# A change to a kernel

A Trainium2 kernel in Tile for eight cores. Each change is traced through the code before it is run; then its result is given, and at the end why.

## The inputs

From the reference program:

~~~python
kernel_name = 'mk_audio_tower_d1_tok_audfeat2048_r4_64c16b'
~~~

The reference program's inputs, by name, type and shape, before any split over the cores:

~~~text
x: bfloat16 [64, 96, 512]
L0_attn_Wq: bfloat16 [2048, 512]
L0_attn_Wk: bfloat16 [512, 512]
L0_attn_Wv: bfloat16 [512, 512]
L0_attn_Wo: bfloat16 [512, 2048]
L0_attn_qn_w: bfloat16 [128]
L0_attn_kn_w: bfloat16 [128]
L0_ffn_w1: bfloat16 [1408, 512]
L0_ffn_w2: bfloat16 [1408, 512]
L0_ffn_w3: bfloat16 [512, 1408]
~~~

## The kernel

This version passes the check below.

~~~python
import numpy as np
import concourse.tile as tile
from concourse import mybir
F32 = mybir.dt.float32
BF = mybir.dt.bfloat16
F16 = mybir.dt.float16
I32 = mybir.dt.int32
AF = mybir.ActivationFunctionType
OP = mybir.AluOpType
AX = mybir.AxisListType
GRP = [list(range(8))]
R8 = ("core_a", "core_b", "hbm")
def input_shard_spec():
    return {
        "x": (R8, None, None),
        "L0_attn_Wq": (R8, None),
        "L0_attn_Wk": (("core_a", "core_b"), "hbm"),
        "L0_attn_Wv": (R8, None),
        "L0_attn_Wo": (None, R8),
        "L0_ffn_w1": ("hbm", ("core_a", "core_b")),
        "L0_ffn_w2": ("hbm", ("core_a", "core_b")),
        "L0_ffn_w3": (R8, None),
    }
def _rope_tab():
    inv = 1.0 / 10000.0 ** (np.arange(0, 128, 2, dtype=np.float32) / 128)
    f = (np.arange(32, dtype=np.float32)[None, :] * inv[:, None]).astype(np.float32)
    c, s = np.cos(f), np.sin(f)
    m = np.zeros((128, 32, 2), np.float32)
    m[0:64, :, 0], m[0:64, :, 1] = c, s
    m[64:128, :, 0], m[64:128, :, 1] = -s, c
    return m
FL = {
    "ab1": "D", "ab2": "A", "cx00": "D", "cx01": "A", "cx02": "A", "cx03": "A", "cx10": "A", "cx11": "A", "cx12": "D",
    "cx13": "A", "dk0": "P", "dk1": "D", "kr0": "D", "kr1": "D", "mf0": "A", "mf1": "A", "mf2": "D", "my00": "A",
    "my01": "A", "my10": "A", "my11": "A", "pb0": "D", "pb1": "D", "prk0": "A", "prk1": "A", "pt0": "D", "pt1": "A",
    "qa0": "D", "qa1": "D", "qa2": "D", "qb0": "P", "qb1": "P", "qb2": "D", "qc0": "D", "qc1": "P", "qc2": "D",
    "qr00": "D", "qr01": "D", "qr02": "A", "qr03": "A", "qr04": "A", "qr05": "D", "qr10": "A", "qr11": "A", "qr12": "A",
    "qr13": "A", "qr14": "A", "qr15": "A", "sc0": "P", "sc1": "D", "u00": "A", "u01": "A", "u02": "A", "u03": "A",
    "u04": "A", "u10": "A", "u11": "D", "u12": "A", "u13": "A", "u14": "A", "vv0": "D", "vv1": "A",
}
def kernel(tc, ins, outs):
    import ml_dtypes
    nc = tc.nc
    bf = ml_dtypes.bfloat16
    rope_d = nc.inline_tensor(_rope_tab().reshape(128, 64).astype(np.float16), name="ropec")
    ident_np = np.zeros((128, 256), np.float32)
    ident_np[:, 0:128] = np.eye(128)
    ident_np[:, 128:256] = 2 * np.eye(128)
    ident_d = nc.inline_tensor(ident_np.astype(bf), name="identc")
    mk = np.zeros((32, 640), np.float32)
    for t in range(32):
        mk[t, t:128:32] = 1.0
        for r in range(16):
            mk[t, 128 + 32 * r + t + 1 : 128 + 32 * r + 32] = -3.0e38
    mask_d = nc.inline_tensor(mk.astype(bf), name="maskc")
    bo = np.zeros((128, 4), np.float32)
    for b in range(4):
        bo[32 * b : 32 * b + 32, b] = 1.0
    bo_d = nc.inline_tensor(bo.astype(bf), name="blkones")
    x = ins["x"]
    out = outs[0]
    from contextlib import ExitStack
    with ExitStack() as es:
        cp = es.enter_context(tc.sbuf_pool(name="cp", bufs=1))
        wk = es.enter_context(tc.sbuf_pool(name="wk", bufs=2))
        psS = es.enter_context(tc.psum_pool(name="psS", bufs=2))
        psG = es.enter_context(tc.psum_pool(name="psG", bufs=2))
        def bigps(name, dt=F32, n=512):
            return psS.tile([128, 2, n], dt, name=name, tag="S")
        def psA(shape, name, dt=F32):
            return psG.tile(shape, dt, name=name, tag="GA")
        def psB(shape, name, dt=F32):
            return psG.tile(shape, dt, name=name, tag="GB")
        PS = (psA, psB)
        wu = cp.tile([128, 1], F32, name="wu")
        nc.vector.memset(wu[:], 0.0)
        wu2 = cp.tile([128, 1], F32, name="wu2")
        nc.scalar.activation(wu2[:], wu[:], AF.Exp)
        ident = cp.tile([128, 2, 128], BF, name="ident")
        mask = cp.tile([32, 640], BF, name="mask")
        bones = cp.tile([128, 4], BF, name="bones")
        rtab = cp.tile([128, 32, 2], F16, name="rtab")
        rdiag = cp.tile([128, 64], F16, name="rdiag")
        rope = cp.tile([128, 32, 2, 64], F16, name="rope")
        ropev = rope[:].rearrange("p t a f -> p t (a f)")
        ones = cp.tile([128, 128], BF, name="ones")
        nc.vector.memset(ones[:], 1.0)
        onesf = cp.tile([128, 128], F32, name="onesf")
        nc.vector.memset(onesf[:], 1.0)
        om = cp.tile([128, 128], BF, name="om")
        nc.vector.memset(om[:], 1.0 / 512)
        nhalf = cp.tile([128, 16], F32, name="nhalf")
        nc.vector.memset(nhalf[:], -0.5)
        vT = cp.tile([128, 4, 8, 33], BF, name="vT")
        nc.vector.memset(vT[:, :, :, 32:33], 1.0)
        pg = cp.tile([128, 4], F32, name="pg")
        nc.vector.memset(pg[:], 0.0)
        xt = cp.tile([128, 2, 3, 512], BF, name="xt")
        xq, xk, xv = xt[:, :, 0, :], xt[:, :, 1, :], xt[:, :, 2, :]
        wqn = cp.tile([128, 2, 512], BF, name="wqn", tag="wq")
        wkn = cp.tile([128, 256], BF, name="wkn")
        wvn = cp.tile([64, 512], BF, name="wvn")
        w12n = cp.tile([88, 2, 8, 128], BF, name="w12n")
        won = cp.tile([128, 4, 256], BF, name="won", tag="wo")
        nw = cp.tile([128, 2], BF, name="nw")
        def ldx(b, eng):
            g, i = divmod(b, 4)
            eng.dma_start(out=xt[32 * i : 32 * i + 32, g], in_=x[b].rearrange("(w c) t -> c w t", w=3))
        ldx(0, nc.sync)
        ldx(1, nc.scalar)
        for b in range(2, 8):
            ldx(b, nc.sync)
        nc.scalar.dma_start(out=wqn[:], in_=ins["L0_attn_Wq"].rearrange("(a p) f -> p a f", p=128))
        nc.scalar.dma_start(out=ident[:], in_=ident_d[:, :].rearrange("p (a f) -> p a f", a=2))
        nc.scalar.dma_start(out=wkn[:], in_=ins["L0_attn_Wk"][:, :])
        nc.scalar.dma_start(out=wvn[:], in_=ins["L0_attn_Wv"][:, :])
        nc.sync.dma_start(out=bones[:], in_=bo_d[:, :])
        nc.sync.dma_start(out=won[:], in_=ins["L0_attn_Wo"].rearrange("(a p) f -> p a f", p=128))
        nc.sync.dma_start(out=rtab[:], in_=rope_d[:, :].rearrange("p (t a) -> p t a", a=2))
        nc.sync.dma_start(out=nw[:, 0:1], in_=ins["L0_attn_qn_w"].rearrange("(p o) -> p o", o=1))
        nc.sync.dma_start(out=nw[:, 1:2], in_=ins["L0_attn_kn_w"].rearrange("(p o) -> p o", o=1))
        nc.sync.dma_start(out=mask[:], in_=mask_d[:, :])
        I = ident[:, 0, :]
        I2 = ident[:, 1, :]
        Ih = cp.tile([128, 128], F16, name="Ih")
        nw1 = cp.tile([128, 2], F32, name="nw1")
        mA = cp.tile([128, 1536], BF, name="mA", tag="mA")
        eA = cp.tile([128, 8, 1536], BF, name="eA")
        mG = cp.tile([128, 4], F32, name="mG")
        eG = cp.tile([128, 8, 4], F32, name="eG")
        mO = cp.tile([128, 2, 512], BF, name="mO")
        eO = cp.tile([128, 8, 2, 512], BF, name="eO")
        mF1 = cp.tile([128, 704], BF, name="mF1")
        eF = [cp.tile([128, 8, 704], BF, name=f"eF{w}") for w in range(2)]
        e3 = cp.tile([128, 8, 11, 64], BF, name="e3")
        my = [[cp.tile([128, 256], BF, name=f"my{g}{h}") for h in range(2)] for g in range(2)]
        ey = [[cp.tile([128, 8, 256], BF, name=f"ey{g}{h}") for h in range(2)] for g in range(2)]
        gam = cp.tile([128, 4], F32, name="gam")
        thr = cp.tile([128, 2, 4], F32, name="thr")
        cc = es.enter_context(
            tc.collective(
                replica_groups=GRP,
                shared_outs=[eA[:], eG[:], eO[:], eF[0][:], eF[1][:], e3[:], *[t[:] for r in ey for t in r]],
                sems=13,
            )
        )
        S = cc.sems
        def bcast(e, m, sem, pat):
            inc = cc.remote_dma_broadcast_einops(e[:], m[:], remote_sem=sem, repeat=pat)
            cc.wait_inc(sem, inc, acquire=[e[:]])
        SC = float(1.0 / np.sqrt(32.0))
        hT = [cp.tile([128, 4, 128], BF, name=f"hT{g}") for g in range(2)]
        y1 = [cp.tile([128, 4, 128], F16, name=f"y1{g}") for g in range(2)]
        vv = [cp.tile([128, 4, 128], F16, name=f"v{g}") for g in range(2)]
        uq = [cp.tile([128, 80, 32], BF, name="uqA"), None]
        sq = [cp.tile([128, 80, 32], BF, name="sqA"), None]
        h2 = [cp.tile([128, 4, 128], BF, name=f"h2{g}") for g in range(2)]
        y2 = [cp.tile([128, 4, 128], F16, name=f"y2{g}") for g in range(2)]
        def warm(n, ps=psA):
            pw = ps([128, 512], "pw") if ps is not None else bigps("pw")[:, 0, :]
            for _ in range(4 * n):
                nc.tensor.matmul(pw[:, 0:128], ones[:], ones[:, 0:128], start=True, stop=True)
        def q_prep():
            pt = psB([128, 4, 256], "ptq", BF)
            for d in range(4):
                for a in range(2):
                    nc.tensor.transpose(pt[:, d, a * 128 : (a + 1) * 128], wqn[:, a, d * 128 : (d + 1) * 128], I)
            nc.vector.tensor_copy(mA[:, 0:1024], pt[:].rearrange("p d f -> p (d f)"))
        def kv_prep():
            pt = psB([128, 512], "ptk", BF)
            for d in range(2):
                nc.tensor.transpose(pt[:, d * 128 : (d + 1) * 128], wkn[:, d * 128 : (d + 1) * 128], I)
            for d in range(4):
                nc.tensor.transpose(pt[:, 256 + d * 64 : 256 + (d + 1) * 64], wvn[:, d * 128 : (d + 1) * 128], I[0:64, 0:64])
            nc.vector.tensor_copy(mA[:, 1024:1536], pt[:])
            bcast(eA, mA, S[0], "R p f -> S p R f")
            w3n = cp.tile([64, 1408], BF, name="w3n", tag="wq")
            nc.vector.memset(w12n[0:1, 0, 0, 0:1], 0.0)
            nc.vector.memset(w12n[0:1, 1, 0, 0:1], 0.0)
            nc.vector.memset(w3n[0:1, 0:1], 0.0)
            nc.sync.dma_start(out=w12n[:, 0], in_=ins["L0_ffn_w1"].rearrange("(a p) f -> p a f", p=88))
            nc.sync.dma_start(out=w12n[:, 1], in_=ins["L0_ffn_w2"].rearrange("(a p) f -> p a f", p=88))
            nc.sync.dma_start(out=w3n[:], in_=ins["L0_ffn_w3"][:, :])
            return w3n
        def rope_build():
            nc.vector.tensor_tensor(rdiag[:], ident[:, 0, 0:64], ident[:, 0, 64:128], OP.add)
            for c in range(4):
                sl = slice(8 * c, 8 * c + 8)
                nc.gpsimd.tensor_tensor(
                    rope[:, sl],
                    rdiag[:].unsqueeze(1).unsqueeze(1).to_broadcast([128, 8, 2, 64]),
                    rtab[:, sl].unsqueeze(3).to_broadcast([128, 8, 2, 64]),
                    OP.mult,
                )
        def wo_prep():
            pt = psB([128, 2, 512], "pto", BF)
            for i in range(2):
                for a in range(4):
                    nc.tensor.transpose(pt[:, i, a * 128 : (a + 1) * 128], won[:, a, i * 128 : (i + 1) * 128], I)
            nc.vector.tensor_copy(mO[:], pt[:])
            bcast(eO, mO, S[2], "R p d f -> S p R d f")
        def vtrans(g):
            pt = psB([128, 4, 128], f"ptv{g}", BF)
            for sb in range(4):
                nc.tensor.transpose(pt[:, sb, :], xv[:, g, sb * 128 : (sb + 1) * 128], I)
            nc.vector.tensor_copy(vT[:, :, 4 * g : 4 * g + 4, 0:32], pt[:].rearrange("p s (b c) -> p s b c", b=4))
        mb = cp.tile([128, 2], BF, name="mb")
        fl = cp.tile([1, 1], I32, name="fl")
        def bound():
            sx = []
            for g in range(2):
                sx.append(wk.tile([128, 2, 512], BF, name="sx", tag="qt", bufs=2))
                nc.vector.tensor_tensor(sx[g][:], xt[:, g, 0:2, :], xt[:, g, 0:2, :], OP.mult)
                yield
            pn = psA([128, 2, 2, 16], "pn")
            for g in range(2):
                for w in range(2):
                    for tb in range(4):
                        nc.tensor.matmul(pn[:, w, g, 4 * tb : 4 * tb + 4], sx[g][:, w, tb * 128 : (tb + 1) * 128], bones[:], start=True, stop=True)
            nc.vector.tensor_reduce(mb[:], pn[:].rearrange("p w g f -> p w (g f)"), AX.X, OP.max)
            yield
            pm = psA([1, 2, 128], "pmb")
            for w in range(2):
                nc.tensor.matmul(pm[:, w, :], mb[:, w : w + 1], I, start=True, stop=True)
            m2 = cp.tile([1, 2], F32, name="m2")
            nc.vector.tensor_reduce(m2[:], pm[:], AX.X, OP.max)
            m3_ = cp.tile([1, 1], F32, name="m3_")
            nc.vector.tensor_tensor(m3_[:], m2[:, 0:1], m2[:, 1:2], OP.mult)
            nc.vector.tensor_scalar(fl[:], m3_[:], 50000.0, None, OP.is_le)
            yield
        pTs, pos = {}, {}
        def s_tile(n):
            pr, sb = divmod(n, 4)
            g, i0 = divmod(2 * pr, 4)
            if sb == 0:
                pTs[pr] = wk.tile([128, 4, 2, 512], BF, name="pT")
            p = bigps("s2")
            for j in range(2):
                sl = slice(32 * (i0 + j), 32 * (i0 + j) + 32)
                nc.tensor.matmul(p[:, j, :], xk[sl, g, sb * 128 : (sb + 1) * 128], xq[sl, g, :], start=True, stop=True)
            nc.scalar.activation(pTs[pr][:, sb], p[:], AF.Exp, scale=SC)
        def pv(n):
            pr, sb = divmod(n, 4)
            g, i0 = divmod(2 * pr, 4)
            if sb == 0:
                pos[pr] = psB([128, 2, 4, 33], "po")
            po, pT = pos[pr], pTs[pr]
            for j in range(2):
                for tb in range(4):
                    first = sb == 0 and j == 0 and tb == 0
                    nc.tensor.matmul(po[:, j, tb, :], pT[:, sb, j, tb * 128 : (tb + 1) * 128], vT[:, sb, 2 * pr + j, :], start=first, stop=(sb == 3), skip_group_check=True)
            if sb == 3:
                rc = wk.tile([128, 2, 4, 1], F32, name="rc")
                nc.vector.reciprocal(rc[:], po[:, :, :, 32:33])
                for j in range(2):
                    i = i0 + j
                    nc.vector.tensor_tensor(hT[g][:, :, 32 * i : 32 * i + 32], po[:, j, :, 0:32], rc[:, j].to_broadcast([128, 4, 32]), OP.mult)
        def tok_slow(b, big=False):
            g, i = divmod(b, 4)
            qs, ks = xq[32 * i : 32 * i + 32, g, :], xk[32 * i : 32 * i + 32, g, :]
            mx = wk.tile([128, 4], F32, name="mx", bufs=1)
            for tb in range(4):
                p = bigps("s1")[:, 0, :] if big else psA([128, 512], "s1")[:]
                nc.tensor.matmul(p, qs[:, tb * 128 : (tb + 1) * 128], ks, start=True, stop=True)
                nc.vector.tensor_reduce(mx[:, tb : tb + 1], p, AX.X, OP.max, negate=True)
            dg = wk.tile([128, 4, 128], BF, name="dg", bufs=1)
            for tb in range(4):
                nc.vector.tensor_scalar(dg[:, tb, :], I, mx[:, tb : tb + 1], None, OP.mult)
            pT = wk.tile([128, 4, 512], BF, name="pTs", tag="ctx", bufs=1)
            for sb in range(4):
                p = bigps("s3")[:, 0, :] if big else psA([128, 512], "s3")[:]
                nc.tensor.matmul(p, ks[:, sb * 128 : (sb + 1) * 128], qs, start=True, stop=False)
                nc.tensor.matmul(p, ones[:], dg[:].rearrange("p a f -> p (a f)"), start=False, stop=True)
                nc.scalar.activation(pT[:, sb, :], p, AF.Exp, scale=SC)
            po = bigps("pos")[:, 0, 0:132].rearrange("p (a f) -> p a f", a=4) if big else psB([128, 4, 33], "pos")[:]
            for tb in range(4):
                for sb in range(4):
                    nc.tensor.matmul(po[:, tb, :], pT[:, sb, tb * 128 : (tb + 1) * 128], vT[:, sb, b, :], start=(sb == 0), stop=(sb == 3))
            rc = wk.tile([128, 4, 1], F32, name="rcs", bufs=1)
            nc.vector.reciprocal(rc[:], po[:, :, 32:33])
            nc.vector.tensor_tensor(hT[g][:, :, 32 * i : 32 * i + 32], po[:, :, 0:32], rc[:].to_broadcast([128, 4, 32]), OP.mult)
        def ev(key, o, i, scale=None):
            if FL[key] == "A":
                if scale is None:
                    nc.scalar.copy(o, i)
                else:
                    nc.scalar.activation(o, i, AF.Copy, scale=scale)
            elif scale is None:
                nc.vector.tensor_copy(o, i)
            else:
                nc.vector.tensor_scalar(o, i, scale, None, OP.mult)
        def el(key):
            return nc.gpsimd if FL[key] == "P" else nc.vector
        def layernorm(g, src, y):
            ps = PS[g]
            pm = ps([128, 128], "pm")
            for d in range(4):
                nc.tensor.matmul(pm[:], om[:], src[:, d, :], start=(d == 0), stop=(d == 3))
            yield
            xc = wk.tile([128, 4, 128], BF, name="xc")
            nc.vector.tensor_tensor(xc[:], src[:], pm[:].unsqueeze(1).to_broadcast([128, 4, 128]), OP.subtract)
            yield
            s2 = wk.tile([128, 4, 128], BF, name="s2q")
            nc.vector.tensor_tensor(s2[:], xc[:], xc[:], OP.mult)
            yield
            pv_ = ps([128, 1], "pv")
            for d in range(4):
                nc.tensor.matmul(pv_[:], s2[:, d, :], om[:, 0:1], start=(d == 0), stop=(d == 3))
            yield
            va = wk.tile([128, 1], F32, name="va")
            nc.vector.tensor_scalar(va[:], pv_[:], 1e-5, None, OP.add)
            rs = wk.tile([128, 1], F32, name="rs")
            nc.gpsimd.tensor_tensor(rs[:], va[:], nhalf[:, 0:1], OP.pow)
            yield
            dg = wk.tile([128, 128], BF, name="dgl")
            nc.vector.tensor_scalar(dg[:], I, rs[:], None, OP.mult)
            yield
            pb = ps([128, 128], "pbl")
            nc.tensor.matmul(pb[:], ones[:], dg[:], start=True, stop=True)
            yield
            nc.vector.tensor_tensor(y[:], xc[:], pb[:].unsqueeze(1).to_broadcast([128, 4, 128]), OP.mult)
            yield
        krs, rqs = {}, {}
        def qkv(g):
            ps = PS[g]
            y = y1[g]
            if g == 1:
                uq[1] = wk.tile([128, 80, 32], BF, name="uqB", tag="pT")
                sq[1] = wk.tile([128, 80, 32], BF, name="sqB", tag="pT")
            u, s2 = uq[g], sq[g]
            st = {}
            def kchain(n):
                if n == 0:
                    pss = bigps("pssk")
                    for kg in range(4):
                        nc.tensor.matmul(pss[:, 0, kg : kg + 1], s2[:, 64 + 4 * kg : 68 + 4 * kg, :], ones[:, 0:1], start=True, stop=True)
                    yield
                    ss = wk.tile([128, 4], F32, name="ssk")
                    nc.vector.tensor_scalar(ss[:], pss[:, 0, 0:4], 1.0 / 128, 1e-6, OP.mult, OP.add)
                    rk = wk.tile([128, 4], F32, name="rk")
                    nc.gpsimd.tensor_tensor(rk[:], ss[:], nhalf[:, 0:4], OP.pow)
                    st["rk"] = rk
                    yield
                elif n == 1:
                    dk = wk.tile([128, 4, 128], F16, name="dk", bufs=1)
                    el(f"dk{g}").tensor_tensor(dk[:], I.unsqueeze(1).to_broadcast([128, 4, 128]), st["rk"][:].unsqueeze(2).to_broadcast([128, 4, 128]), OP.mult)
                    st["dk"] = dk
                    yield
                else:
                    prk = bigps("prk")
                    nc.tensor.matmul(prk[:, 0, :], ones[:], st["dk"][:].rearrange("p a f -> p (a f)"), start=True, stop=True)
                    yield
                    kr = wk.tile([128, 16, 32], F16, name="kr")
                    ev(f"prk{g}", kr[:].rearrange("p h t -> p (h t)"), prk[:, 0, :])
                    krs[g] = kr
                    yield
            for n, hb in enumerate([4, 0, 1, 2, 3]):
                p = ps([128, 4, 128], "pq")
                for j in range(4):
                    for d in range(4):
                        if hb < 4:
                            hd = 4 * hb + j
                            w = eA[:, hd // 2, d * 256 + (hd % 2) * 128 : d * 256 + (hd % 2) * 128 + 128]
                        else:
                            w = eA[:, 2 * j + d // 2, 1024 + (d % 2) * 128 : 1152 + (d % 2) * 128]
                        nc.tensor.matmul(p[:, j, :], w, y[:, d, :], start=(d == 0), stop=(d == 3))
                    if j == 1:
                        yield
                yield
                c = 0 if hb < 4 else 1
                src = p[:].rearrange("p h (b t) -> p h b t", b=4)
                pat = "p (b h) t -> p h b t" if hb < 4 else "p (h b) t -> p h b t"
                sl = slice(16 * hb, 16 * hb + 16)
                ev(f"u{g}{n}", u[:, sl, :].rearrange(pat, b=4), src, nw1[:, c : c + 1])
                yield
                nc.scalar.activation(s2[:, sl, :].rearrange(pat, b=4), src, AF.Square)
                yield
                if 1 <= n <= 3:
                    yield from kchain(n - 1)
            pvv = ps([128, 512], "pvv")
            for d in range(4):
                nc.tensor.matmul(pvv[:], y[:, d, :], eA[:, :, 1280 + d * 64 : 1344 + d * 64], start=(d == 0), stop=(d == 3))
            yield
            ev(f"vv{g}", vv[g][:].rearrange("p g d -> p (g d)"), pvv[:])
            yield
        def attn(g):
            ps = PS[g]
            u, s2, v = uq[g], sq[g], vv[g]
            pss = ps([128, 16], "pss")
            for k in range(16):
                nc.tensor.matmul(pss[:, k : k + 1], s2[:, 4 * k : 4 * k + 4, :], ones[:, 0:1], start=True, stop=True)
            yield
            ss = wk.tile([128, 16], F32, name="ss")
            nc.vector.tensor_scalar(ss[:], pss[:], 128e-6, None, OP.add)
            rq = wk.tile([128, 16, 1], F32, name="rq")
            nc.gpsimd.tensor_tensor(rq[:].rearrange("p a o -> p (a o)"), ss[:], nhalf[:], OP.pow)
            yield
            qr = wk.tile([128, 80, 32], F16, name="qr")
            t0 = 0
            for n, w in enumerate([6, 6, 5, 5, 5, 5]):
                p = ps([128, 6, 80], "pqr")
                for t in range(w):
                    nc.tensor.matmul(p[:, t, :], ropev[:, t0 + t, :], u[:, :, t0 + t], start=True, stop=True)
                yield
                ev(f"qr{g}{n}", qr[:, :, t0 : t0 + w], p[:, 0:w, :].rearrange("p t h -> p h t"))
                t0 += w
                yield
            kr = krs[g]
            el(f"kr{g}").tensor_tensor(kr[:], kr[:], qr[:, 64:80, :], OP.mult)
            yield
            psc = ps([128, 16, 32], "psc")
            nc.tensor.matmul(psc[:].rearrange("p a s -> p (a s)"), mask[:, 0:128], mask[:, 128:640], start=True, stop=False)
            for k in range(16):
                nc.tensor.matmul(psc[:, k, :], qr[:, 4 * k : 4 * k + 4, :], kr[:, k, :], start=False, stop=(k == 15))
            yield
            mx = wk.tile([128, 16, 1], F32, name="mxa")
            nc.vector.tensor_reduce(mx[:].rearrange("p a o -> p (a o)"), psc[:], AX.X, OP.max)
            yield
            sc = wk.tile([128, 16, 32], F32, name="sc", bufs=1)
            nc.vector.tensor_tensor(sc[:], psc[:], mx[:].to_broadcast([128, 16, 32]), OP.subtract)
            yield
            el(f"sc{g}").tensor_tensor(sc[:], sc[:], rq[:].to_broadcast([128, 16, 32]), OP.mult)
            yield
            ex = wk.tile([128, 16, 32], F16, name="ex")
            nc.scalar.activation(ex[:], sc[:], AF.Exp)
            yield
            sm = wk.tile([128, 16, 1], F32, name="sm")
            nc.vector.tensor_reduce(sm[:].rearrange("p a o -> p (a o)"), ex[:], AX.X, OP.add)
            yield
            rc = wk.tile([128, 16, 1], F32, name="rca")
            nc.vector.reciprocal(rc[:], sm[:])
            yield
            pb = wk.tile([128, 16, 32], F16, name="pb")
            el(f"pb{g}").tensor_tensor(pb[:], ex[:], rc[:].to_broadcast([128, 16, 32]), OP.mult)
            yield
            ppt = ps([128, 4, 128], "ppt", F16)
            pbv = pb[:].rearrange("p (g b) s -> p g (b s)", g=4)
            for gg in range(4):
                nc.tensor.transpose(ppt[:, gg, :], pbv[:, gg, :], Ih[:])
            yield
            pTa = wk.tile([128, 4, 128], F16, name="pTa")
            ev(f"pt{g}", pTa[:], ppt[:])
            yield
            if g == 0:
                ctx = wk.tile([128, 16, 4, 32], F16, name="ctx", bufs=1)
            else:
                ctx = wk.tile([128, 16, 4, 32], F16, name="ctx1", tag="pT")
            for b in range(4):
                pc = ps([128, 16, 32], "pc")
                sl = slice(32 * b, 32 * b + 32)
                for gg in range(4):
                    nc.tensor.matmul(pc[:, 4 * gg : 4 * gg + 4, :], v[sl, gg, :], pTa[sl, gg, :], start=True, stop=True)
                yield
                ev(f"cx{g}{b}", ctx[:, :, b, :], pc[:])
                yield
            po = ps([128, 4, 128], "pwo")
            cv = ctx[:].rearrange("p h b t -> p h (b t)")
            for D in range(4):
                for hd in range(16):
                    nc.tensor.matmul(po[:, D, :], eO[:, hd // 2, hd % 2, D * 128 : (D + 1) * 128], cv[:, hd, :], start=(hd == 0), stop=(hd == 15))
                yield
            nc.vector.tensor_tensor(h2[g][:], po[:], hT[g][:], OP.add)
            yield
        def ffn(g):
            hid = wk.tile([128, 12, 128], F16, name="hid")
            for ab in range(3):
                na = min(4, 11 - 4 * ab)
                p = bigps("pf")
                for w in range(2):
                    wv = eF[w][:].rearrange("p (d h) f -> p d (h f)", d=4)
                    for j in range(na):
                        a = 4 * ab + j
                        for d in range(4):
                            nc.tensor.matmul(p[:, w, j * 128 : (j + 1) * 128], wv[:, d, 128 * a : 128 * a + 128], y2[g][:, d, :], start=(d == 0), stop=(d == 3))
                    yield
                th = wk.tile([128, 512], F16, name="th", bufs=1)
                nc.scalar.activation(th[:, 0 : na * 128], p[:, 0, 0 : na * 128], AF.Tanh, scale=-0.5)
                yield
                nc.vector.scalar_tensor_tensor(hid[:, 4 * ab : 4 * ab + na].rearrange("p a f -> p (a f)"), th[:, 0 : na * 128], 1.0, p[:, 1, 0 : na * 128], OP.add, OP.mult)
                yield
            for h in range(2):
                p = PS[g]([128, 256], "py")
                for d in range(2):
                    nc.tensor.matmul(p[:, d * 128 : (d + 1) * 128], h2[g][:, 2 * h + d, :], I2, start=(d == 0), stop=False, skip_group_check=True)
                for a in range(11):
                    nc.tensor.matmul(p[:], hid[:, a, :], e3[:, 4 * h : 4 * h + 4, a, :], start=False, stop=(a == 10), skip_group_check=True)
                yield
                ev(f"my{g}{h}", my[g][h][:], p[:], 0.5)
                yield
                w = 32 if g == 1 and h == 1 else 128
                parts = [slice(k, k + w) for k in range(0, 128, w)]
                for k, p_ in enumerate(parts):
                    sem = S[6 + 2 * g + h + k]
                    inc = cc.remote_dma_broadcast_einops(ey[g][h][p_], my[g][h][p_], remote_sem=sem, repeat="R p f -> S p R f")
                    cc.wait_inc(sem, inc, acquire=[ey[g][h][p_]])
                yield
                ov = out.rearrange("(r g b) t (h d) -> g h (b t) r d", r=8, g=2, h=2)[g, h]
                for p_ in parts:
                    nc.sync.dma_start(out=ov[p_], in_=ey[g][h][p_])
                yield
        def gather_ffn():
            ab = wk.tile([88, 1024], BF, name="ab", tag="qt", bufs=2)
            nc.scalar.activation(ab[:], w12n[:, 0].rearrange("p a f -> p (a f)"), AF.Abs, accum_out=pg[0:88, 0:1])
            yield
            for w, src in ((1, w12n[:, 1].rearrange("p a f -> p (a f)")), (2, w3n[:])):
                n = src.shape[0]
                if FL[f"ab{w}"] == "A":
                    ab = wk.tile([n, src.shape[1]], BF, name="ab", tag="qt", bufs=2)
                    nc.scalar.activation(ab[:], src, AF.Abs, accum_out=pg[0:n, w : w + 1])
                else:
                    nc.vector.tensor_reduce(pg[0:n, w : w + 1], src, AX.X, OP.add, apply_absolute_value=True)
                yield
            pgt = bigps("pgt")
            nc.tensor.matmul(pgt[:, 0, 0:4], onesf[:], pg[:], start=True, stop=True)
            yield
            nc.vector.tensor_copy(mG[:], pgt[:, 0, 0:4])
            yield
            bcast(eG, mG, S[1], "R p f -> S p R f")
            yield
            nc.vector.tensor_reduce(gam[:], eG[:].rearrange("p r f -> p f r"), AX.X, OP.add)
            n = 1.0 / (1408 * 512)
            nc.vector.tensor_scalar(thr[:, 0, :], gam[:], 0.5 * n, 0.5e-8, OP.mult, OP.add)
            nc.vector.tensor_scalar(thr[:, 1, :], gam[:], -0.5 * n, -0.5e-8, OP.mult, OP.add)
            yield
            for w in range(2):
                t = wk.tile([88, 8, 128], BF, name="qt", tag="qt", bufs=2)
                el(f"qa{w}").tensor_scalar(t[:], w12n[:, w], thr[0:88, 0, w : w + 1], None, OP.is_gt)
                yield
                el(f"qc{w}").tensor_scalar(w12n[:, w], w12n[:, w], thr[0:88, 1, w : w + 1], None, OP.is_lt)
                yield
                el(f"qb{w}").tensor_tensor(t[:], w12n[:, w], t[:], OP.subtract)
                yield
                pt = bigps(f"ptw{w}", BF, 352)
                ptv = pt[:].rearrange("p a f -> p (a f)")
                for a in range(8):
                    nc.tensor.transpose(ptv[:, a * 88 : (a + 1) * 88], t[:, a, :], I[0:88, 0:88])
                yield
                mF = mF1 if w else cp.tile([128, 704], BF, name="mF0", tag="mA")
                ev(f"mf{w}", mF[:], ptv)
                yield
                bcast(eF[w], mF, S[3 + w], "R p f -> S p R f")
                yield
            q3 = wk.tile([64, 1408], BF, name="q3", tag="qt", bufs=2)
            el("qa2").tensor_scalar(q3[:], w3n[:], thr[0:64, 0, 2:3], None, OP.is_gt)
            yield
            el("qc2").tensor_scalar(w3n[:], w3n[:], thr[0:64, 1, 2:3], None, OP.is_lt)
            yield
            el("qb2").tensor_tensor(q3[:], w3n[:], q3[:], OP.subtract)
            yield
            pt = bigps("ptw3", BF, 352)
            ptv = pt[:].rearrange("p a f -> p (a f)").rearrange("p (a f) -> p a f", f=64)
            for a in range(11):
                nc.tensor.transpose(ptv[:, a, :], q3[:, a * 128 : (a + 1) * 128], I[0:64, 0:64])
            yield
            m3 = cp.tile([128, 11, 64], BF, name="m3", tag="wo")
            ev("mf2", m3[:], ptv)
            yield
            bcast(e3, m3, S[5], "R p a f -> S p R a f")
            yield
        E = mybir.EngineType
        ms = ExitStack()
        ms.enter_context(tc.manual_schedule(engines={E.PE, E.Activation, E.DVE, E.Pool, E.SP}))
        B0 = bound()
        LN = [layernorm(g, hT[g], y1[g]) for g in range(2)]
        LM = [layernorm(g, h2[g], y2[g]) for g in range(2)]
        Q = [qkv(g) for g in range(2)]
        G = gather_ffn()
        st = {"b": B0, "l": LN[0], "L": LN[1], "m": LM[0], "M": LM[1], "q": Q[0], "Q": Q[1], "g": G}
        st["a"], st["A"], st["f"], st["F"] = attn(0), attn(1), ffn(0), ffn(1)
        def tok_s():
            for n in range(4, 16):
                s_tile(n)
                yield
        def tok_p():
            for n in range(1, 16):
                pv(n)
                yield
        safe = []
        def tok_j():
            safe.append(nc.values_load(fl[0:1, 0:1], min_val=0, max_val=1))
            with tc.If(safe[0] == 0):
                for b in range(4):
                    tok_slow(b)
            yield
        def tok_i():
            with tc.If(safe[0] == 0):
                for b in range(4, 8):
                    tok_slow(b, True)
            yield
        def filler(ps):
            while True:
                warm(1, ps)
                yield
        def once(f, *args):
            f(*args)
            yield
        st["s"], st["p"], st["i"], st["w"] = tok_s(), tok_p(), tok_i(), filler(None)
        st["x"], st["j"], st["o"], st["v"] = filler(psA), tok_j(), once(wo_prep), once(vtrans, 1)
        def go(order):
            for c in order:
                if c != " ":
                    next(st[c], None)
        warm(6)
        s_tile(0)
        s_tile(1)
        warm(1)
        q_prep()
        s_tile(2)
        vtrans(0)
        s_tile(3)
        w3n = kv_prep()
        pv(0)
        go("b b")
        nc.vector.tensor_copy(Ih[:], I)
        nc.vector.tensor_scalar(nw1[:], nw[:], 1.0, None, OP.add)
        rope_build()
        go(
            "sppspxsbvsbpspppsjsosllpsppslllplspxllsppqqqpqqqiqqqLqgLLqqqqqqLqqqqLqqLLqLqQQqggaaQQaQaaQ"
            "agggaaaQaQQQQaaaaQQaQQQgQQQaQQQQaQaQqggqAagaAAAAAaaaAAAAAaAAgAgggaaAaaAAaaaaAQaaagQagAAAAA"
            "AAaAAAgAggggggaAgAAmAmAmmAAmmmAmAfMMMfffgfMMffMffMfMFFffFfFffFFFFFFFfFfFfFfFFFFFfF"
        )
        del st["w"], st["x"]
        for c in st:
            for _ in st[c]:
                print("left", c)
        ms.close()
~~~

## The check

Each version is built for the chip and then run in the instruction-level simulator with its race detector on. The run must end, and the outputs must be finite and agree with the reference within bounds. A version can fail by a data race, a semaphore race, a deadlock, NaN or inf, wrong values, a read of memory that it has not written, or a refusal by the build. The simulator fills memory that was never written with NaN and refuses most reads of bytes that still belong to an earlier tile. Tile gives a tile its slot at its first write; tiles of one tag take their slots in the order in which the code first writes them, while other ready work may be reordered; a deadlock over slots is found when the kernel is built.

## Change 1, to the kernel above

~~~diff
--- before.py
+++ after.py
@@ -1,6 +1,7 @@
 import numpy as np
 import concourse.tile as tile
 from concourse import mybir
+from concourse.replica_groups import get_cc_xor_peer_info
 F32 = mybir.dt.float32
 BF = mybir.dt.bfloat16
 F16 = mybir.dt.float16
@@ -141,7 +142,7 @@
             tc.collective(
                 replica_groups=GRP,
                 shared_outs=[eA[:], eG[:], eO[:], eF[0][:], eF[1][:], e3[:], *[t[:] for r in ey for t in r]],
-                sems=13,
+                sems=10,
             )
         )
         S = cc.sems
@@ -487,17 +488,6 @@
                 yield
                 ev(f"my{g}{h}", my[g][h][:], p[:], 0.5)
                 yield
-                w = 32 if g == 1 and h == 1 else 128
-                parts = [slice(k, k + w) for k in range(0, 128, w)]
-                for k, p_ in enumerate(parts):
-                    sem = S[6 + 2 * g + h + k]
-                    inc = cc.remote_dma_broadcast_einops(ey[g][h][p_], my[g][h][p_], remote_sem=sem, repeat="R p f -> S p R f")
-                    cc.wait_inc(sem, inc, acquire=[ey[g][h][p_]])
-                yield
-                ov = out.rearrange("(r g b) t (h d) -> g h (b t) r d", r=8, g=2, h=2)[g, h]
-                for p_ in parts:
-                    nc.sync.dma_start(out=ov[p_], in_=ey[g][h][p_])
-                yield
         def gather_ffn():
             ab = wk.tile([88, 1024], BF, name="ab", tag="qt", bufs=2)
             nc.scalar.activation(ab[:], w12n[:, 0].rearrange("p a f -> p (a f)"), AF.Abs, accum_out=pg[0:88, 0:1])
@@ -623,4 +613,18 @@
         for c in st:
             for _ in st[c]:
                 print("left", c)
+        pieces = [(0, 0), (0, 1), (1, 0), (1, 1)]
+        for arm in tc.SwitchCoreId([E.Pool, E.SP], n=128):
+            me = arm.logical % 8
+            if me:
+                to = get_cc_xor_peer_info(int(arm.logical), me)
+                for g, h in pieces:
+                    cc.remote_dma(ey[g][h][:, me, :], my[g][h][:], remote_sem=S[6 + 2 * g + h], pid=to.peer_pid, routing_id=to.peer_routing_id, dma_engine_mask=to.peer_dma_mask)
+            else:
+                inc = sum(bin(get_cc_xor_peer_info(int(arm.logical) ^ r, r).peer_dma_mask).count("1") for r in range(1, 8))
+                for g, h in pieces:
+                    cc.wait_inc(S[6 + 2 * g + h], inc, acquire=[ey[g][h][:]])
+                    ov = out.rearrange("(r g b) t (h d) -> g h (b t) r d", r=8, g=2, h=2)[g, h]
+                    nc.sync.dma_start(out=ov[:, 0], in_=my[g][h][:])
+                    nc.sync.dma_start(out=ov[:, 1:8], in_=ey[g][h][:, 1:8])
         ms.close()
~~~

### Trace

1. The diff, hunk by hunk.
   - Import: adds `get_cc_xor_peer_info`.
   - Collective: `sems=13` becomes `sems=10`.
   - `ffn` tail: removes the broadcast of `my` into `ey`, its `wait_inc`, the output DMA and two yields.
   - After the drain loop: adds `tc.SwitchCoreId([E.Pool, E.SP], n=128)`. Arms with `me != 0` send four `my` tiles into the peer's `ey[g][h][:, me, :]` on S[6..9]. The `me == 0` arm waits on those semaphores and writes `out`.

2. Semaphore indices. The earlier users are S[0] (eA), S[1] (eG), S[2] (eO), `S[3 + w]` giving 3 and 4, and S[5] (e3). The new index `6 + 2 * g + h` gives 6, 7, 8, 9. The old tail needed S[9 + k] for k = 0..3, so 9..12, which explains 13. Ten semaphores cover 0..9, each with one use, so the smaller count holds.

3. Removed yields. `ffn` yields four times for each of three `ab` trips, 12 in all. Each h trip yielded four times and now yields twice, so the generator goes from 20 resumptions to 16. Does that move a read ahead of its producer? The first read of `e3` follows the 12th yield, so it is on the 13th resumption before and after. Only the h = 1 trip comes two resumptions earlier. It needs `h2[g]`, `hid` and `e3`, all already read by the h = 0 trip. Extra letters call `next(st[c], None)`, which is harmless.

4. Slots after that shift. `ffn(0)` takes "py" from psA and `ffn(1)` takes it from psB, two slots each. In psA, the earlier LM[0] tiles have their last reader in `layernorm`, before `f` begins. The two "py" tiles of one g are each read by `ev(f"my{g}{h}", ...)` in the following step. No slot now waits on the removed sends, because `my` and `ey` are cp tiles with names of their own.

5. Sender arms, by hand. For logical 1, `me` = 1 and the peer is 1 ^ 1 = 0. For logical 5, 5 ^ 5 = 0. For logical 7, 7 ^ 7 = 0. For logical 13, `me` = 5 and 13 ^ 5 = 8, its group's first core. Each sends `my[g][h][:]`, [128, 256] BF, to `ey[g][h][:, me, :]`, also [128, 256]. The `my` tile is written in full by `ev` before the drain loop ends, so the source exists and Tile tracks that read after write.

6. Can two senders overlap? The middle index is `me`, 1..7, so the seven destinations are disjoint 512-byte stretches per partition. `ey` is listed in `shared_outs` and nobody else writes it now. Could a send reach core 0 before it has entered the collective? Each sender's `my` depends on eA, eO, eF and e3, which include core 0's contribution, so core 0 is already inside.

7. The receiving count. On logical 0, r = 1..7 evaluates `get_cc_xor_peer_info(r, r)`, exactly the arguments used by sender r (`int(arm.logical)` = r, `me` = r). The sum of the mask bits therefore describes the same masks that the senders pass. The Trainium skill's page "DMA: Bandwidth & Descriptors" states that each participating engine posts its own increment after its data and that only the full count means landed. The wait asks for the total of all seven sends, so no subset satisfies it, provided the helper's bits are the engines that post. The helper's body is left out.

8. Waits without partners. Cores 1..7 neither wait on S[6..9] nor receive on them. Core 0 sends nothing and waits for seven sends that do not depend on its tail. The dependency runs one way, so there is no cycle.

9. The output reads on core 0. `ov[:, 0]` is [128, 256] from `my[g][h][:]`, the core's own rank 0 data. `ov[:, 1:8]` is [128, 7, 256] from `ey[g][h][:, 1:8]`, slices 1..7, all written by the senders. Slice 0 of `ey` is never written and is never read. The `acquire` covers the tile before the SP DMA, so arrival orders the read. With r as the outer row block, `r = me` matches the old "R p f -> S p R f" placement. Core 0's `out` is complete: 8 ranks × 2 g × 2 h.

10. The other seven cores' `out`. Before, every core ran `nc.sync.dma_start(out=ov[p_], in_=ey[g][h][p_])` with all eight ranks in `ey`, so every core wrote the whole of `out = outs[0]`. Does any line still write it where `me` is 1..7? Their arm holds only `cc.remote_dma(...)` with destination `ey`. The one remaining writer of `out` is in the `else`. On seven of eight cores `outs[0]` therefore gets no byte. The file gives no output placement naming core 0 as the sole owner, and the earlier `S` axis in the repeat pattern delivered the full result everywhere. Unwritten memory is filled with NaN.

11. Engine legality. Pool and SP are the switched engines; `dma_start` on SP and SBUF-to-SBUF sends are DMA work, with no PSUM operand. The `ov[:, 0]` rows are 512 contiguous bytes. The Trainium skill does not say how the core switch is built, so that closes only as far as the code shows.

12. Weighing. Semaphore counts, peers, slices and slots agree. What stands is step 10: outputs of cores 1..7 are never written, on every schedule. If the check compares each core's output, as the former all-core broadcast suggests, NaN is met there. The comparison lines are left out, and a check that reads only core 0 would find complete values. The forecast is NaN in an output, with real room for a pass.

Verdict before the run: it produces NaN or inf (chance of passing: 40 in 100).

### Result

The version passed the check.

## Why change 1 passed

A near version read memory that it had not written, or went out of bounds:

~~~text
concourse.bass_interp.WorkerFailure: Worker process crashed during simulation: 2 (exit code 1), 3 (exit code 1), 4 (exit code 1), 5 (exit code 1), 6 (exit code 1), 7 (exit code 1), 8 (exit code 1)
Worker 2 raised RuntimeError: Attempt to read data for sbuf tensor ey00_169 (id: 43) accessed memory that's uninitialized
(The other workers' errors are in this exception's `raised`, and on stderr.)
~~~

From that version to this one:

~~~diff
--- before.py
+++ after.py
@@ -615,5 +615,5 @@
                 print("left", c)
         pieces = [(0, 0), (0, 1), (1, 0), (1, 1)]
-        for arm in tc.SwitchCoreId([E.Pool], n=128):
+        for arm in tc.SwitchCoreId([E.Pool, E.SP], n=128):
             me = arm.logical % 8
             if me:
@@ -625,7 +625,6 @@
                 for g, h in pieces:
                     cc.wait_inc(S[6 + 2 * g + h], inc, acquire=[ey[g][h][:]])
-        for g, h in pieces:
-            ov = out.rearrange("(r g b) t (h d) -> g h (b t) r d", r=8, g=2, h=2)[g, h]
-            nc.sync.dma_start(out=ov[:, 0], in_=my[g][h][:])
-            nc.sync.dma_start(out=ov[:, 1:8], in_=ey[g][h][:, 1:8])
+                    ov = out.rearrange("(r g b) t (h d) -> g h (b t) r d", r=8, g=2, h=2)[g, h]
+                    nc.sync.dma_start(out=ov[:, 0], in_=my[g][h][:])
+                    nc.sync.dma_start(out=ov[:, 1:8], in_=ey[g][h][:, 1:8])
         ms.close()
~~~

The riskiest place is the read of `ey`. After the change only core 0 of each group receives into it, in slices 1..7. The senders `me` = 1..7 write `ey[g][h][:, me, :]` there, and on cores 1..7 no line writes `ey`. The read `in_=ey[g][h][:, 1:8]` stands in the `else` arm, so only core 0 executes it, and it reads exactly the seven slices sent. Rank 0 comes from `my[g][h][:]`.

`[E.Pool, E.SP]` puts SP, which issues these DMAs, under the switch. `acquire=[ey[g][h][:]]` in the same arm makes the read wait for that arm's `inc`.

The near version switched only Pool and issued the output DMAs after the join, on every core. Its message names `ey00` in worker 2 as uninitialized, and workers 2 to 8 crashed: seven, the number of cores that receive nothing. Only worker 2's text is printed; that the other six failed on the same read is likely. A read after the join waits for the largest count over the arms, and the join pads the other cores' semaphores up to that count. On cores 1..7 the wait could therefore end with no bytes landed, and a count does not write bytes.

The passing cores 1..7 write nothing to `out`. The result shows that this check does not fail for that, though the comparison lines are not printed. The deciding rule, no read of unwritten memory, comes from the check and the message.

On a chip. No chip run of this version is shown, and a pass in the simulator leaves that open.

The trace in hindsight. Step 10 went wrong, and step 12 built the forecast on it. Its finding that seven cores write no byte of `out` is correct. Its next move, "Unwritten memory is filled with NaN", assumed that all eight copies of `out` are compared. The earlier broadcast delivered a full result everywhere, but that does not show that each copy is checked.

The stated rules fail a read of unwritten memory, and no printed kernel line reads `out`. The arms were also deliberate: core 0's `ov[:, 0]` and `ov[:, 1:8]` make one complete output. That supported treating core 0's copy as the result, though only the run confirms it.

Steps 5 to 7 and 9 hold, and step 9 names the slices that matter. Step 8 is right that there is no cycle, but its statement that cores 1..7 do not wait on S[6..9] is too strong: the end of the kernel waits for every announced count, and there the padding at the join satisfies it. Steps 9 and 10 place the `ey` read on core 0, yet no step asked what would happen if another core ran that read, or why `E.SP` is in the switch list. That question, which the near version fails, was the real risk. The yield and semaphore counts in steps 2 and 3 recount correctly.

To carry over. When an all-core broadcast becomes a gather to one core, check that every read of the gathered buffer runs only on the receiving core, with its issuing engine in the switch list. An output left unwritten on the other cores is a failure only if something reads it or the check compares those cores' copies.
